# A change to a kernel

A Trainium2 kernel in raw Bass. Each change is traced through the code before it is run; then its result is given, and at the end why.

## The inputs

From the reference program:

~~~python
kernel_name = 'mk_prb_d1_jaxref_r8_17feb4'
~~~

The reference program's inputs, by name, type and shape:

~~~text
L0_attn_x: float32 [4, 512, 256]
L0_attn_W_q: float32 [256, 256]
L0_attn_W_kv: float32 [256, 256]
L0_attn_W_o: float32 [256, 256]
L0_ffn_sw1: float32 [2, 256, 176]
L0_ffn_sb1: float32 [2, 176]
L0_ffn_sw2: float32 [2, 176, 256]
L0_ffn_sb2: float32 [2, 256]
L0_ffn_rw1: float32 [32, 256, 176]
L0_ffn_rb1: float32 [32, 176]
L0_ffn_rw2: float32 [32, 176, 256]
L0_ffn_rb2: float32 [32, 256]
L0_ffn_router_w: float32 [256, 32]
L0_ffn_router_b: float32 [32]
~~~

## The kernel

This version passes the check below. Parts that the changes do not touch are left out, as marked.

~~~python
import numpy as np
from contextlib import ExitStack
import concourse.bass as bass
from concourse import mybir
F32, F16, I32, U16, U8 = mybir.dt.float32, mybir.dt.float16, mybir.dt.int32, mybir.dt.uint16, mybir.dt.uint8
P = 128
B, S, D = 4, 512, 256
TOK = B * S
NT = TOK // P
TB = S // P
KD = D // P
HEADS = 16
HD = D // HEADS
NF = HD // 2
E = 32
NS = 2
EA = E + NS
# ... lines 18 to 22 left out
TABLE = P
NBLK = TABLE - 1
EPS = 1e-5
SC = 16.0
NPROD = 3
GS = 2
NW = EA // GS
assert GS == NS and E % GS == 0
# ... lines 31 to 35 left out
FAR = float(3 << 22)
NONE = -3.0e38
assert (TOK * TOPK + E * (P - 1) + E - TOPK) // P <= NBLK and TABLE % LOAD == 0
C_PIDX = 0
C_TOKID = C_PIDX + 1
C_IDENT = C_TOKID + NT
C_HEADSUM = C_IDENT + P
C_ALL = C_HEADSUM + HEADS
# ... lines 44 to 50 left out
def build(nc, a, out):
# ... lines 52 to 55 left out
    with ctx:
        def sb(name, shape, dt):
            return ctx.enter_context(nc.sbuf_tensor(name, shape, dt))
        def sem(name):
            return ctx.enter_context(nc.semaphore(name))
# ... lines 61 to 63 left out
        XR = sb("XR", [P, NT * D], F32)
# ... lines 65 to 72 left out
        SR = sb("SR", [P, NT * D], F32)
# ... lines 74 to 76 left out
        TR = sb("TR", [P, KD * TOK], F32)
# ... lines 78 to 85 left out
        TE = NT * E
        ROW = E + 2
        prb = cut(TR, 0, TE).rearrange("p (t e) -> p t e", t=NT)
# ... lines 89 to 93 left out
        again = cut(TR, at, TE // 2, F16)
# ... lines 95 to 97 left out
        G1, G2 = GS * KD * HID, GS * 2 * D
        W1 = sb("W1", [P, NW * G1], F32)
        W2 = sb("W2", [P, NW * G2], F32)
        GR = sb("GR", [P, 3 * (G1 + G2)], F32)
        GR_WORDS = 3 * (G1 + G2)
        def raw_first(step):
            slot = step + AHEAD_SLOTS
            return cut(W1, slot * G1, G1) if slot < NW else cut(GR, (slot - NW) * (G1 + G2), G1)
        def raw_second(step):
            slot = step + AHEAD_SLOTS
            words, n = (SH * D, P) if step == NW - 1 else (G2, HC)
            return cut(W2, slot * G2, words, rows=n) if slot < NW else cut(GR, (slot - NW) * (G1 + G2) + G1, words, rows=n)
        w1sh, w1sl = (cut(W1, (NW - 1) * G1 + i * G1 // 2, G1 // 2, F16).rearrange("p (k h) -> p k h", k=KD) for i in range(2))
        w2sh, w2sl = (cut(W2, (NW - 1) * G2 + i * SH * D // 2, SH * D // 2, F16) for i in range(2))
# ... lines 112 to 117 left out
        assert LISTS + 2 * TOPK * D + 4 * S <= (NW - 1) * G1
# ... lines 119 to 137 left out
        ones_s = cut(GR, LASTBUF + TOK // 2, S)
        assert LASTBUF + TOK // 2 + S <= GR_WORDS
        places = [(W1, LISTS), (W1, LISTS + TOPK * D), (GR, TOK // 2), (W2, WHOLE)]
        rows = [cut(*places[r], TOPK * D) for r in range(ROWS)]
        sums = [cut(W1, SPARE + i * D, D) for i in range(2)]
        assert TOK // 2 + TOPK * D <= LASTBUF and WHOLE + TOPK * D <= (NW - 1) * G2
        b2p = [sb(f"b2{h}", [E + NS, D], F16) for h in "hl"]
        aw = [[sb(f"aw{n}{h}", [P, KD, D], F16) for h in "hl"] for n in "qk"]
        bw = [sb(f"bw{h}", [P, NPROD, D], F16) for h in "hl"]
        cf = sb("cf", [P, C_ALL], F32)
        ch = sb("ch", [P, H_ALL], F16)
        rw = sb("rw", [P, KD, E], F32)
        rb = sb("rb", [P, E], F32)
        b1, b1s = (sb(n, [HC, E * 2], F32) for n in ("b1", "b1s"))
        b1sh, b1shs = (sb(n, [P, SH], F32) for n in ("b1sh", "b1shs"))
        b2 = sb("b2", [E + NS, D], F32)
        stats = sb("stats", [P, NT, 6], F32)
        mv = sb("mv", [P, NT, 2], F32)
        std, rstd, rstd1, t16a, t16b = (sb(n, [P, NT], F32) for n in ("std", "rstd", "rstd1", "t16a", "t16b"))
        rwc = sb("rwc", [P, KD, E], F32)
# ... lines 158 to 164 stand in the diff
        slot_h, blk_h = (sb(n, [P, NT, TOPK], F16) for n in ("slot_h", "blk_h"))
        row_of = sb("row_of", [P, NT, TOPK], I32)
        token_of = sb("token_of", [P, TABLE], I32)
        unused = cut(XR, 0, TABLE)
        ebc = sb("ebc", [P, 1], F32)
        experts = sb("experts", [1, TABLE], I32)
        NV = 2 * TB * HEADS
        sv, rv, rvi = (sb(n, [P, NV], F32) for n in ("sv", "rv", "rvi"))
        xs_dram = nc.dram_tensor("xs_dram", [TOK, XROW], U16, kind="Internal").ap()
        y_dram = nc.dram_tensor("y_dram", [NBLK * P, D], F32, kind="Internal").ap()
        ps = [ctx.enter_context(nc.psum_tensor(f"ps{i}", [P, 512], F32)) for i in range(8)]
        ps_x = [ps[i][:, 0:D].bitcast(F16) for i in (0, 1)]
        ps_h = [ps[i][0:HC, 0:2 * P] for i in (2, 3, 6)]
        ps_y = [ps[i][:, 0:D] for i in (4, 5, 7)]
        logits, left = ([ps[at + h][:, 0:NT // 2 * ROW].rearrange("p (t e) -> p t e", e=ROW) for h in range(2)] for at in (4, 0))
        ident32, headsum = cf[:, C_IDENT:C_IDENT + P], cf[:, C_HEADSUM:C_ALL]
        tri, ones16, ident16 = (ch[:, i:i + P] for i in (H_TRI, H_ONES, H_IDENT))
        counting = ch[:, H_COUNT:H_SLOT].rearrange("p (s k) -> p s k", k=TOPK)
        slots = ch[:, H_SLOT:H_NEG]
        minus16 = ch[:, H_NEG:H_ALL]
        s_x = [sem(f"s_x{g}") for g in range(B)]
        s_raw, s_const, s_cf, s_rw = sem("s_raw"), sem("s_const"), sem("s_cf"), sem("s_rw")
        s_sent, s_prod, s_rcp = sem("s_sent"), sem("s_prod"), sem("s_rcp")
        s_one, s_csum, s_rwc, s_again = sem("s_one"), sem("s_csum"), sem("s_rwc"), sem("s_again")
        s_w = [sem(f"s_w{step}") for step in range(NW)]
        s_wh, s_wd = sem("s_wh"), sem("s_wd")
        s_up, s_uh, s_ul = sem("s_up"), sem("s_uh"), sem("s_ul")
        s_ab, s_abs, s_abl = sem("s_ab"), sem("s_abs"), sem("s_abl")
        s_lt, s_lte = sem("s_lt"), sem("s_lte")
        s_xn, s_xh, s_xs, s_xsd = sem("s_xn"), sem("s_xh"), sem("s_xs"), sem("s_xsd")
        s_gs, s_gd, s_xT = sem("s_gs"), sem("s_gd"), sem("s_xT")
        s_d = sem("s_d")
        s_var, s_std, s_ln = sem("s_var"), sem("s_std"), sem("s_ln")
        s_tr, s_xt = sem("s_tr"), sem("s_xt")
        s_log, s_dl, s_exp = sem("s_log"), sem("s_dl"), sem("s_exp")
# ... lines 200 to 202 left out
        s_eb, s_ebr = sem("s_eb"), sem("s_ebr")
        s_lists = sem("s_lists")
        s_bias = sem("s_bias")
        s_hold = sem("s_hold")
        s_g = [sem(f"s_g{r}") for r in range(XRING)]
        s_T, s_X, s_H, s_R, s_C, s_S, s_L, s_Y = (sem("s_" + n) for n in "TXHRCSLY")
        s_yd = [sem(f"s_yd{r}") for r in range(RING)]
        s_acc = sem("s_acc")
        s_r = [sem(f"s_r{r}") for r in range(ROWS)]
        s_row = sem("s_row")
        s_sum, s_add, s_rest = sem("s_sum"), sem("s_add"), sem("s_rest")
        s_gt, s_gtc, s_gtl = sem("s_gt"), sem("s_gtc"), sem("s_gtl")
        s_sp, s_spc = sem("s_sp"), sem("s_spc")
        s_sq, s_nm, s_rt = sem("s_sq"), sem("s_nm"), sem("s_rt")
        s_rv, s_rx, s_ex = sem("s_rv"), sem("s_rx"), sem("s_ex")
        s_p32, s_ph, s_pl = sem("s_p32"), sem("s_ph"), sem("s_pl")
        s_sh, s_shr, s_shh, s_shl = sem("s_sh"), sem("s_shr"), sem("s_shh"), sem("s_shl")
        s_v = sem("s_v")
        s_o = sem("s_o")
        s_out = sem("s_out")
# ... lines 223 to 229 stand in the diff
        N_SMALL = 2 * KD + NPROD
# ... lines 231 to 237 stand in the diff
        def low_done(eng, step):
            if step < PE_STEPS:
                eng.wait_ge(s_ul, 2 * GS * (step + 1))
            else:
                eng.wait_ge(s_wd, 2 * (step + 1 - PE_STEPS))
        def high_done(step):
            return 2 * (step + 1 - PE_STEPS)
        def stored(r):
            return 16 * len(range(r, NBLK, RING))
        def hold(eng, s, value):
            eng.wait_ge(s, value)
            eng.sem_inc(s_hold, 1)
        def small(c):
            return (aw[c // KD], c % KD) if c < 2 * KD else (bw, c - 2 * KD)
        def small_bank(c):
            return ps[(6, 2, 3, 4)[c // 2]][:, c % 2 * D:(c % 2 + 1) * D]
        def unit(u):
            step, part = divmod(u, 2 * GS)
            raw, hi, lo = split(step)[part // GS]
            rows, words = (P, KD * HID) if part < GS else (HC, 2 * D)
            return ps[2 + u % 2][0:rows, 0:words], raw[:, part % GS, :], hi[:, part % GS, :], lo[:, part % GS, :]
        def split(step):
            raw = [raw_first(step), raw_second(step)]
            if step == NW - 1:
                return [(raw[0], cut(W1, step * G1, G1 // 2, F16), cut(W1, step * G1 + G1 // 2, G1 // 2, F16)),
                        (raw[1], w2sh, w2sl)]
            both = [cut(W1, step * G1, G1, F16).rearrange("p (e s n) -> p e s n", e=GS, s=2),
                    cut(W2, step * G2, G2, F16, rows=HC).rearrange("p (e s n) -> p e s n", e=GS, s=2)]
            return [(r.rearrange("p (e n) -> p e n", e=GS), w[:, :, 0, :], w[:, :, 1, :]) for r, w in zip(raw, both)]
# ... lines 267 to 271 left out
        def expert_numbers(engine):
            numbers = []
            def of(blk):
                if blk == len(numbers):
                    numbers.extend(nc.values_load_multi_w_load_instructions(
                        experts[0:1, blk:blk + LOAD], engines=[engine], min_val=0, max_val=E - 1,
                        skip_runtime_bounds_check_because="the table holds the least of a count and E - 1")[1])
                return numbers[blk]
            return of
        def at_byte(t, at, words, dt):
            return t.bitcast(U8)[:, bass.ds(at, words * (4 if dt == F32 else 2))].bitcast(dt)
        with nc.Block() as block:
            @block.sync
            def _(eng):
                for g in range(B):
                    eng.dma_start(xn[:, g * TB:(g + 1) * TB, :],
                                  a["x"][g].rearrange("(t p) d -> p t d", p=P)).then_inc(s_x[g], 16)
                def weights(step):
                    eng.dma_start(raw_first(step), a["w1"][:, step * G1:(step + 1) * G1]).then_inc(s_w[step], 16)
                    eng.dma_start(raw_second(step),
                                  a["w2s"] if step == NW - 1 else a["w2"][:, step * G2:(step + 1) * G2]).then_inc(s_w[step], 16)
                for step in range(PE_STEPS):
                    weights(step)
                for dst, name in zip((*w_raw, f_mat, g_mat), ("wq", "wkv", "woT", "f_mat", "g_mat")):
                    eng.dma_start(dst, a[name]).then_inc(s_raw, 16)
# ... lines 297 to 307 stand in the diff
                                            xs_dram[g * S:(g + 1) * S, 0:2 * D]).then_inc(s_xT, 16)
# ... lines 309 to 314 stand in the diff
                eng.dma_start(acc, a["x"].rearrange("b (t p) d -> p (b t) d", p=P)).then_inc(s_acc, 16)
                with eng.Fori(0, B) as b:
                    for tt in range(TB):
                        t = TB * b + tt
                        hold(eng, s_rest, STORED + TB * b + tt + 1)
                        hold(eng, s_add, TB * b + tt + 1)
                        eng.dma_start(out.rearrange("b s d -> (b s) d")[bass.ds(t * P, P), :],
                                      acc[:, bass.ds(t, 1), :].rearrange("p a d -> p (a d)")).then_inc(s_out, 16)
# ... lines 323 to 340 stand in the diff
                eng.wait_ge(s_lists, 2)
                eng.wait_ge(s_xsd, 16)
                eng.wait_ge(s_gd, 16)
                for blk in range(NBLK):
                    if blk >= XRING:
                        eng.wait_ge(s_Y, blk - XRING + 1)
                    if blk > AHEAD:
                        eng.wait_ge(s_T, blk - AHEAD)
                    eng.indirect_dma_start(
                        out=xg[blk % XRING].bitcast(U16), out_offset=None, in_=xs_dram,
                        in_offset=bass.IndirectOffsetOnAxis(ap=token_of[:, blk:blk + 1], axis=0)).then_inc(s_g[blk % XRING], 16)
                for r in range(RING):
                    eng.wait_ge(s_yd[r], stored(r))
                eng.wait_ge(s_L, NBLK)
                def attention_heard(n):
                    if n == 7:
                        eng.wait_ge(s_nm, 1)
                    elif n == 12:
                        eng.wait_ge(s_ex, 2)
                    elif n == 15:
# ... lines 361 to 404 left out
            def _(eng):
# ... lines 406 to 416 left out
                def unit_high(u):
                    if u % (2 * GS) == 0:
                        eng.wait_ge(s_w[u // (2 * GS)], 32)
                    _, raw, hi, _ = unit(u)
                    eng.activation(hi, raw, ACT.Copy, scale=SC).then_inc(s_uh, 1)
                def unit_low(u):
                    psum, _, _, lo = unit(u)
                    eng.wait_ge(s_up, u + 1)
                    eng.activation(lo, psum, ACT.Copy, scale=SC).then_inc(s_ul, 1)
                def units_split(some):
                    for u in some:
                        unit_high(u)
                        if u >= 1:
                            unit_low(u - 1)
                def small_high(c):
                    w, k = small(c)
                    eng.wait_ge(s_ab, min(c | 1, N_SMALL - 1) + 1)
                    eng.activation(w[0][:, k, :], small_bank(c), ACT.Copy, scale=SC).then_inc(s_abs, 1)
                eng.wait_ge(s_cf, 16)
                eng.activation(warm[:, :], cf[:, C_IDENT:C_IDENT + 1], ACT.Sqrt).then_inc(s_bias, 1)
                def columns_out(c):
                    g, k = c // KD, c % KD
                    eng.wait_ge(s_tr, c + 1)
                    eng.activation(xT32[:, k, g * S:(g + 1) * S], ps[c % 4][:, :], ACT.Copy).then_inc(s_xt, 1)
                def logits_out(g):
                    eng.wait_ge(s_lt, g + 1)
                    eng.activation(log_T[:, g * S:(g + 1) * S], ps[6 + g % 2][0:E, :], ACT.Copy).then_inc(s_lte, 1)
                for g in range(B):
                    for k in range(KD):
                        columns_out(KD * g + k)
                    if 1 <= g < B - 1:
                        logits_out(g - 1)
                eng.wait_ge(s_var, 1)
                eng.activation(std[:, :], t16a[:, :], ACT.Sqrt).then_inc(s_std, 1)
                logits_out(B - 2)
# ... lines 452 to 465 stand in the diff
                def tokens(t):
                    r = t % 3
                    eng.wait_ge(s_oh, 2 * t + 1)
                    if t >= 3:
# ... lines 470 to 486 stand in the diff
                    tokens(t)
                    if t == 2:
                        eng.wait_ge(s_gates, 1)
                        eng.activation(gates_s, gates[:, :, :], ACT.Copy, scale=1.0 / (SC * SC)).then_inc(s_gs, 1)
                        eng.wait_ge(s_gs, 1)
                        eng.dma_start(xs_dram[:, 2 * D:].rearrange("(t p) c -> p t c", p=P),
                                      gates_s.rearrange("p t e -> p (t e)").bitcast(U16).rearrange("p (t e) -> p t e", t=NT)
                                      ).then_inc(s_gd, 16)
                for step in range(PE_STEPS, SOON):
                    high(step)
                def constants_late():
                    low_done(eng, NW - 1)
                    eng.activation(ones_s, ones16[:, 0:1].to_broadcast([P, S]), ACT.Copy).then_inc(s_gtc, 1)
                    eng.activation(gT[0][E:E + NS, :], ones16[E:E + NS, 0:1].to_broadcast([NS, TOK]), ACT.Copy,
                                   scale=SC / NS).then_inc(s_gtc, 1)
                    eng.activation(b2p[0][:, :], b2[:, :], ACT.Copy, scale=SC).then_inc(s_gtc, 1)
                    eng.activation(warm[:, :], cf[:, C_IDENT:C_IDENT + 1], ACT.Sqrt).then_inc(s_bias, 1)
                eng.wait_ge(s_bias, 4)
                eng.wait_ge(s_lists, 2)
                expert = expert_numbers(mybir.EngineType.Activation)
# ... lines 507 to 533 left out
                def spectra_out(b, first=False):
                    if not first:
                        hold(eng, s_v, STEPS * (b - 1) + 5)
                    for c in range(4):
                        dst = (q32, k32)[c // 2][:, c % 2, :]
                        hold(eng, s_sp, 4 * b + c + 1)
                        eng.activation(dst, ps[c][:, :], ACT.Copy, scale=1.0 / (SC * SC)).then_inc(s_spc, 1)
                        hold(eng, s_spc, 4 * b + c + 1)
                        eng.activation(work[c], dst, ACT.Square).then_inc(s_sq, 1)
                def roots(b):
                    hold(eng, s_nm, b + 1)
                    eng.activation(sv[:, :], ps[0][:, 0:NV], ACT.Sqrt).then_inc(s_rt, 1)
                def units(b, chunks):
                    hold(eng, s_shl, SH * b + 1)
                    for c in chunks:
                        n = SHC[c]
                        hold(eng, s_sh, SH * b + c + 1)
                        eng.activation(h32s[0:n, c, :], ps[6 + c % 2][0:n, :], ACT.Relu,
# ... lines 552 to 566 left out
                spectra_out(0, first=True)
# ... lines 568 to 572 left out
                with eng.Fori(0, B - 1) as b:
# ... lines 574 to 580 left out
                products_high(B - 1)
            @block.vector
            def _(eng):
                n_d = [0]
                def own(ins):
                    ins.then_inc(s_d, 1)
                    n_d[0] += 1
                    eng.wait_ge(s_d, n_d[0])
                eng.memset(ones32, 1.0 / D).then_inc(s_one, 1)
                own(eng.memset(ones_e[:, :], 1.0))
                for h in range(2):
                    eng.memset(logits[h][:, :, E:ROW], NONE).then_inc(s_sent, 1)
                for t in range(NT):
                    if t == 2 * TB:
                        eng.wait_ge(s_csum, 1)
                        for k in range(KD):
                            eng.scalar_tensor_tensor(rwc[:, k, :], ps[7][:, 0:E], -1.0, rw[:, k, :],
                                                     ALU.mult, ALU.add).then_inc(s_rwc, 1)
                    eng.wait_ge(s_x[t // TB], 16)
                    eng.bn_stats(stats[:, t, :], xn[:, t, :]).then_inc(s_ln, 1)
                for t in range(NT):
                    eng.wait_ge(s_ln, t + 1)
                    eng.bn_aggr(mv[:, t, :], stats[:, t, :]).then_inc(s_ln, 1)
                eng.wait_ge(s_ln, 2 * NT)
                eng.tensor_scalar(t16a[:, :], mv[:, :, 1], EPS, None, ALU.add).then_inc(s_var, 1)
                eng.wait_ge(s_std, 1)
                own(eng.reciprocal(t16b[:, :], std[:, :]))
                own(eng.tensor_tensor(t16b[:, :], t16b[:, :], t16a[:, :], ALU.mult))
                own(eng.tensor_tensor(t16b[:, :], t16b[:, :], std[:, :], ALU.add))
# ... lines 610 to 620 stand in the diff
                for h in range(2):
                    eng.tensor_tensor(logits[h][:, :, 0:E], logits[h][:, :, 0:E],
                                      rstd1[:, halves[h]].unsqueeze(2).to_broadcast([P, HALF, E]), ALU.mult).then_inc(s_top, 1)
                for h in range(2):
                    eng.wait_ge(s_top, h + 1)
                    eng.tensor_tensor(logits[h][:, :, 0:E], logits[h][:, :, 0:E],
                                      rb[:, :].unsqueeze(1).to_broadcast([P, HALF, E]), ALU.add).then_inc(s_top, 1)
                for t in range(NT):
                    if t % HALF == 0:
                        eng.wait_ge(s_top, 3 + t // HALF)
                    eng.max(m8[:, t, :], logits[t // HALF][:, t % HALF, 0:E]).then_inc(s_top, 1)
                eng.wait_ge(s_top, 4 + NT)
                own(eng.memset(m8[:, :, TOPK:8], NONE))
                for t in range(NT):
                    eng.match_replace(left[t // HALF][:, t % HALF, :], m8[:, t, :], logits[t // HALF][:, t % HALF, :], NONE).then_inc(s_top, 1)
                for h in range(2):
                    eng.wait_ge(s_top, 4 + NT + (h + 1) * HALF)
                    eng.tensor_scalar(mask[:, halves[h], :], left[h][:, :, 0:E], NONE / 2, None, ALU.is_lt).then_inc(s_mask, 1)
                for h in range(2):
                    eng.tensor_tensor(logits[h][:, :, 0:E], logits[h][:, :, 0:E],
                                      m8[:, halves[h], 0:1].to_broadcast([P, HALF, E]), ALU.subtract).then_inc(s_dl, 1)
                def small_low(c):
                    w, k = small(c)
# ... lines 644 to 651 stand in the diff
                below = ps[1][:, :]
# ... lines 653 to 663 stand in the diff
                own(eng.tensor_tensor(below, pos, below, ALU.add))
                own(eng.scalar_tensor_tensor(rank, below.rearrange("p (e t) -> p t e", e=E), 1.0, mask, ALU.add, ALU.mult))
                for t in range(NT):
                    eng.max(posk[:, t, :], rank[:, t, :]).then_inc(s_top, 1)
                eng.wait_ge(s_top, 4 + 3 * NT)
                place = posk[:, :, 0:TOPK]
                blk_f = ps[0][:, 0:NT * TOPK].rearrange("p (t k) -> p t k", t=NT)
                own(eng.tensor_scalar(blk_f, place, -(P / 2 + 0.5), 1.0 / P, ALU.add, ALU.mult))
                own(eng.tensor_scalar(blk_f, blk_f, FAR, FAR, ALU.add, ALU.subtract))
                eng.tensor_scalar(blk_h[:, :, :], blk_f, 1.0, None, ALU.add).then_inc(s_blk, 1)
                eng.scalar_tensor_tensor(slot_h[:, :, :], blk_f, -float(P), place, ALU.mult, ALU.add).then_inc(s_blk, 1)
                for t in range(NT):
                    r = t % 3
                    if t >= 3:
                        eng.wait_ge(s_tab, TOPK * (t - 2))
                    if t == 0:
                        eng.wait_ge(s_xs, NT)
                    eng.wait_ge(s_blk, 1)
                    eng.tensor_tensor(oh_raw[:, r, :, :], counting, blk_h[:, t, :].unsqueeze(1).to_broadcast([P, P, TOPK]),
                                      ALU.is_equal).then_inc(s_oh, 1)
                    eng.wait_ge(s_blk, 2)
                    eng.tensor_tensor(oh_slot[:, r, :, :], counting, slot_h[:, t, :].unsqueeze(1).to_broadcast([P, P, TOPK]),
                                      ALU.is_equal).then_inc(s_oh, 1)
                    if t == 0:
                        eng.wait_ge(s_prod, 1)
                        own(eng.tensor_reduce(t16a[:, :], gates[:, :, :], AX, ALU.add))
                        eng.reciprocal(t16b[:, :], t16a[:, :]).then_inc(s_rcp, 1)
                    elif t == 3:
                        own(eng.tensor_scalar(row_of[:, :, :], place, 1.0, None, ALU.subtract))
                    elif t == 4:
                        own(eng.tensor_scalar(nblk[:, :], cum[:, :], cf[:, C_PIDX:C_PIDX + 1], None, ALU.is_le))
# ... lines 695 to 702 stand in the diff
                eng.scalar_tensor_tensor(token_of[:, :], ps[7][:, 0:TABLE], -1.0, unused, ALU.add, ALU.add).then_inc(s_lists, 1)
                def low(step):
                    eng.wait_ge(s_wh, high_done(step))
                    for raw, w_hi, w_lo in split(step):
                        eng.scalar_tensor_tensor(w_lo, raw, SC, w_hi, ALU.mult, ALU.subtract).then_inc(s_wd, 1)
                def gates_out(n, bank):
                    raw, cols = ps[bank][0:E, D:2 * D], slice(n * 2 * P, (n + 1) * 2 * P)
                    own(eng.tensor_scalar(gT[0][0:E, cols], raw, SC, None, ALU.mult))
                    eng.scalar_tensor_tensor(gT[1][0:E, cols], raw, SC, gT[0][0:E, cols], ALU.mult, ALU.subtract).then_inc(s_gtl, 1)
                def beside(blk):
                    if blk in LOW_AT:
                        low(LOW_AT[blk])
                    if blk == 52:
                        eng.wait_ge(s_gtc, 3)
                        eng.scalar_tensor_tensor(b2p[1][:, :], b2[:, :], SC, b2p[0][:, :], ALU.mult, ALU.subtract).then_inc(s_gtl, 1)
                def tokens_out(blk):
                    eng.wait_ge(s_T, blk + 1)
                    if blk in PIECE_AT:
                        gates_out(PIECE_AT.index(blk), blk % 2)
                    eng.tensor_copy(xgT[:, blk % RING, :, :].rearrange("p c s -> p (c s)"), ps_x[blk % 2]).then_inc(s_X, 1)
# ... lines 723 to 725 left out
                def units_lo(blk):
                    eng.wait_ge(s_C, blk + 1)
                    eng.tensor_tensor(h_lo[:, blk % RING, :, :], h32[:, blk % RING, :, :], h_hi[:, blk % RING, :, :],
                                      ALU.subtract).then_inc(s_S, 1)
# ... lines 730 to 733 left out
                def attention(b):
                    def needs(n):
                        eng.wait_ge(s_v, STEPS * b + n)
                    def inverse_norms(step):
# ... lines 738 to 742 left out
                        if step == 1:
                            eng.tensor_tensor(rv[:, :], rv[:, :], ps[0][:, 0:NV], ALU.mult).then_inc(s_v, 1)
                        elif step == 2:
                            eng.tensor_tensor(rv[:, :], rv[:, :], sv[:, :], ALU.add).then_inc(s_v, 1)
                        else:
                            eng.reciprocal(rvi[:, :], rv[:, :]).then_inc(s_rv, 1)
                    def normalise(step):
                        eng.wait_ge(s_ex, 2 * b + step + 1)
                        if step == 0:
                            ins = eng.tensor_tensor(kn32, k32, ps[1][:, :].unsqueeze(1).to_broadcast([P, 2, S]), ALU.mult)
                        else:
                            ins = eng.scalar_tensor_tensor(qn32, q32, SC, ps[2][:, :].unsqueeze(1).to_broadcast([P, 2, S]),
                                                           ALU.mult, ALU.mult)
                        ins.then_inc(s_v, 1)
                    def sum_over_time(c):
                        needs(4)
                        eng.tensor_tensor_scan(kc32[:, c, :], ones_s, kn32[:, c, :], 0.0, ALU.mult, ALU.add).then_inc(s_v, 1)
                    def products(step):
                        needs(9 if step == 4 else 7)
                        if step < 2:
                            eng.tensor_tensor(work[4 + step], qn32[:, step, :], kc32[:, 1 - step, :], ALU.mult).then_inc(s_v, 1)
                        elif step < 4:
                            c = step - 2
                            eng.tensor_tensor(prod32[:, c, :], qn32[:, c, :], kc32[:, c, :], ALU.mult).then_inc(s_p32, 1)
                        else:
                            eng.tensor_tensor(prod32[:, 2, :], work[4], work[5], ALU.add).then_inc(s_p32, 1)
                    def units_low(c):
                        n = SHC[c]
                        eng.wait_ge(s_shh, SH * b + c + 1)
                        eng.tensor_tensor(hs_lo[0:n, c, bass.ds(b * S, S)], h32s[0:n, c, :], hs_hi[0:n, c, bass.ds(b * S, S)],
                                          ALU.subtract).then_inc(s_shl, 1)
                    def products_low(c):
                        eng.wait_ge(s_ph, NPROD * b + c + 1)
                        eng.tensor_tensor(p_lo[:, c, bass.ds(b * S, S)], prod32[:, c, :], p_hi[:, c, bass.ds(b * S, S)],
                                          ALU.subtract).then_inc(s_pl, 1)
# ... lines 778 to 783 left out
                def rest(t):
# ... lines 785 to 787 left out
                    eng.scalar_tensor_tensor(tile(t), ps[4 + t % 2][:, 0:D], 1.0 / (SC * SC), tile(t),
                                             ALU.mult, ALU.add).then_inc(s_rest, 1)
                def routed(t, count=TOPK):
# ... lines 791 to 793 left out
                    eng.tensor_reduce(sums[t % 2], rows[t % ROWS][:, 0:count * D].rearrange("p (k d) -> p d k", k=count),
                                      AX, ALU.add).then_inc(s_sum, 1)
# ... lines 796 to 798 left out
                    ins = eng.tensor_tensor(tile(t), sums[t % 2], tile(t), ALU.add)
# ... lines 800 to 805 left out
                    eng.tensor_tensor(tile(t), rows[t % ROWS][:, count * D:], tile(t), ALU.add).then_inc(s_add, 1)
# ... lines 807 to 818 left out
                for b in range(B - 1):
# ... lines 820 to 841 left out
            def _(eng):
                eng.sem_inc(s_rest, STORED)
                eng.sem_inc(s_shl, 1)
                def raw_columns(g):
                    eng.wait_ge(s_x[g], 16)
                    for k in range(KD):
# ... lines 848 to 850 left out
                        for tt in range(TB):
                            ins = eng.transpose(ps[c % 4][:, tt * P:(tt + 1) * P], xn[:, g * TB + tt, k * P:(k + 1) * P], ident32)
                        ins.then_inc(s_tr, 1)
                def raw_logits(g):
# ... lines 855 to 857 left out
                    for k in range(KD):
                        ins = eng.matmul(ps[6 + g % 2][0:E, :], rwc[:, k, :], xT32[:, k, g * S:(g + 1) * S],
                                         start=(k == 0), stop=(k == KD - 1))
                    ins.then_inc(s_lt, 1)
                def logits_back(g):
                    eng.wait_ge(s_lte, g + 1)
                    for t in range(g * TB, (g + 1) * TB):
                        ins = eng.transpose(logits[t // (NT // 2)][:, t % (NT // 2), 0:E], log_T[:, t * P:(t + 1) * P], ident32[0:E, 0:E])
                    return ins
                def small_weights(c):
                    if c == N_EARLY:
                        eng.wait_ge(s_ul, UNITS)
                        eng.wait_ge(s_exp, 1)
                    for k in range(KD):
                        if c < 2 * KD:
                            lhs, m, rhs = w_raw[c // KD], c % KD, f_mat
                        else:
                            lhs, m, rhs = g_mat, c - 2 * KD, w_raw[2]
                        ins = eng.matmul(small_bank(c), lhs[:, k, m * P:(m + 1) * P], rhs[:, k, :],
                                         start=(k == 0), stop=(k == KD - 1))
                    ins.then_inc(s_ab, 1)
# ... lines 879 to 882 left out
                for k in range(KD):
                    ins = eng.matmul(ps[7][:, 0:E], ones32, rw[:, k, :], start=(k == 0), stop=(k == KD - 1))
# ... lines 885 to 888 left out
                raw_logits(0)
                raw_columns(2)
                raw_logits(1)
                logits_back(0)
                raw_columns(3)
                raw_logits(2)
                logits_back(1)
                raw_logits(3)
                logits_back(2)
                logits_back(3).then_inc(s_log, 1)
                def unit_product(u):
                    if u >= 2:
                        eng.wait_ge(s_ul, u - 1)
                    if u % (2 * GS) == 0:
                        eng.wait_ge(s_w[u // (2 * GS)], 32)
                    psum, raw, hi, _ = unit(u)
                    n = raw.shape[0]
                    eng.matmul(psum, ident32[0:n, 0:n], raw, start=True, stop=False)
                    eng.wait_ge(s_uh, u + 1)
                    eng.matmul(psum, minus16[0:n, 0:n], hi, start=False, stop=True).then_inc(s_up, 1)
# ... lines 909 to 926 stand in the diff
                    eng.wait_ge(s_tok, t + 1)
                    for k in range(TOPK):
                        eng.matmul(ps[7][:, 0:P], oh_slot[:, r, :, k], oh_blk[:, r, :, k],
# ... lines 930 to 936 stand in the diff
                    if blk >= 2:
                        eng.wait_ge(s_X, blk - 1)
                    for c in range(4):
                        ins = eng.transpose(ps_x[blk % 2][:, c * P:(c + 1) * P], xg[r][:, c * P:(c + 1) * P], ident16)
                    if blk in PIECE_AT:
                        n = PIECE_AT.index(blk)
                        for half in range(2):
                            ins = eng.transpose(ps[blk % 2][0:E, D + half * P:D + (half + 1) * P], gates[:, 2 * n + half, :], ident32)
                    ins.then_inc(s_T, 1)
                expert = expert_numbers(mybir.EngineType.PE)
                def layer1(blk):
                    r = blk % RING
                    at = expert(blk) * (4 * KD * HID)
                    w1 = {(m, k, part): at_byte(W1[:, :], at + 2 * (part * KD * HID + k * HID + m * HC), HC, F16)
                          for m in range(2) for k in range(KD) for part in range(2)}
                    for ap in w1.values():
                        eng.lower_ap(ap, for_matmul_weights=True)
                    eng.wait_ge(s_X, blk + 1)
                    if blk < E and blk % GS == 0:
                        low_done(eng, blk // GS)
# ... lines 957 to 980 left out
                eng.wait_ge(s_lists, 2)
                eng.wait_ge(s_abl, N_SMALL)
                pipeline([(-3, layer2), (0, layer1), (3, transposes)])
                low_done(eng, NW - 1)
                eng.wait_ge(s_gtl, 1 + PIECES)
                eng.wait_ge(s_xT, 16 * B)
                eng.wait_ge(s_R, 2 * NBLK)
                eng.wait_ge(s_Y, NBLK)
                def spectra(b, first=False):
                    if not first:
                        eng.wait_ge(s_rv, b)
                        eng.wait_ge(s_v, STEPS * (b - 1) + 5)
                    for c in range(4):
                        if not first:
# ... lines 995 to 997 left out
                        for k in range(KD):
                            for wp, xp in ((w[0], xT_hi), (w[0], xT_lo), (w[1], xT_hi)):
                                ins = eng.matmul(ps[c][:, :], wp[:, k, m * P:(m + 1) * P], xp[:, k, bass.ds(b * S, S)],
# ... lines 1001 to 1003 left out
                def shared_units(b, chunks, first=False):
                    for c in chunks:
                        if not (first and c < 2):
# ... lines 1007 to 1009 left out
                        for k in range(KD):
                            for wp, xp in ((w1sh, xT_hi), (w1sh, xT_lo), (w1sl, xT_hi)):
                                ins = eng.matmul(ps[6 + c % 2][0:SHC[c], :], wp[:, k, units], xp[:, k, bass.ds(b * S, S)],
# ... lines 1013 to 1015 left out
                def norms(b):
                    eng.wait_ge(s_sq, 4 * b + 4)
                    for n in range(2):
                        for tt in range(TB):
                            at = (n * TB + tt) * HEADS
                            for c in range(2):
                                ins = eng.matmul(ps[0][:, at:at + HEADS], work[2 * n + c][:, tt * P:(tt + 1) * P], headsum,
                                                 start=(c == 0), stop=(c == 1))
                    ins.then_inc(s_nm, 1)
                def spread(b):
                    for j, n in enumerate((1, 0)):
                        eng.wait_ge(s_rx, 2 * b + j + 1)
                        for tt in range(TB):
                            ins = eng.transpose(ps[1 + j][:, tt * P:(tt + 1) * P], rvx[:, n, tt * P:(tt + 1) * P], ident32)
                        ins.then_inc(s_ex, 1)
                def second_layers(b, tiles):
                    eng.wait_ge(s_pl, NPROD * b + NPROD)
                    eng.wait_ge(s_shl, SH * b + SH + 1)
                    for tt in tiles:
# ... lines 1035 to 1042 left out
                        for j, (lhs, rhs) in enumerate(parts):
                            ins = eng.matmul(ps[4 + tt % 2][:, 0:D], lhs, rhs, start=(j == 0), stop=(j == len(parts) - 1))
                        ins.then_inc(s_o, 1)
                for b in range(2):
                    spectra(b, first=b == 0)
                    shared_units(b, (0, 1), first=b == 0)
# ... lines 1049 to 1063 left out
                with eng.Fori(0, B - 2) as b:
                    batch(b)
                batch(B - 2, last=True)
                second_layers(B - 1, range(TB))
# ... lines 1068 to 1100 left out
def kernel(**inputs):
# ... lines 1102 to 1125 left out
    out = nc.dram_tensor("out", (B, S, D), F32, kind="ExternalOutput").ap()
# ... lines 1127 to 1129 left out
~~~

## The check

Each version is built for the chip and then run in the instruction-level simulator with its race detector on. The run must end, and the outputs must be finite and agree with the reference within bounds. A version can fail by a data race, a semaphore race, a deadlock, NaN or inf, wrong values, a read of memory that it has not written, or a refusal by the build. The simulator fills memory that was never written with NaN and refuses most reads of bytes that still belong to an earlier tile.

## Change 1, to the kernel above

~~~diff
--- before.py
+++ after.py
@@ -158,7 +158,7 @@
         warm = sb("warm", [P, 1], F32)
         gates = sb("gates", [P, NT, E], F32)
         m8 = sb("m8", [P, NT, 8], F32)
-        cnt, nblk, cum, first = (sb(n, [P, E], F32) for n in ("cnt", "nblk", "cum", "first"))
+        nblk, cum, first = (sb(n, [P, E], F32) for n in ("nblk", "cum", "first"))
         ones_e = sb("ones_e", [P, E], F32)
         posk = sb("posk", [P, NT, 8], F32)
         blk_f = sb("blk_f", [P, NT, TOPK], F32)
@@ -223,7 +223,7 @@
         AHEAD = 4
         PIECES = NT // 2
         PIECE_AT = [56 + 7 * n for n in range(PIECES)]
-        XT_AT = [6 + 8 * g for g in range(B)]
+        XT_AT = [18 + 7 * g for g in range(B)]
         STEPS = 9
         STORED = 2
         N_RAW, N_CONST = 5, 6
@@ -231,7 +231,8 @@
         PE_STEPS, SOON = 2, 4
         UNITS = 2 * GS * PE_STEPS
         N_EARLY = 2
-        FIRST_LOADS = 9
+        FIRST_LOADS, EARLY_LOADS = 9, 12
+        LOAD_AT = {3 * n: EARLY_LOADS + n for n in range(NW - EARLY_LOADS)}
         LOW_AT = {1 + 23 * n // 10: SOON + n for n in range(NW - SOON)}
         HIGH_AT = {max(0, blk - 2): step for blk, step in LOW_AT.items()}
         assert all(blk < GS * step for blk, step in LOW_AT.items()) and len(HIGH_AT) == NW - SOON
@@ -297,11 +298,10 @@
                 for step in range(PE_STEPS, FIRST_LOADS):
                     weights(step)
                 eng.wait_ge(s_gd, 16)
-                for step in range(FIRST_LOADS, NW - 1):
+                for step in range(FIRST_LOADS, EARLY_LOADS):
                     weights(step)
                 eng.wait_ge(s_csum, 1)
                 eng.wait_ge(s_ab, N_SMALL)
-                weights(NW - 1)
                 eng.wait_ge(s_xsd, 16)
                 def xT_out(g):
                     eng.dma_start_transpose(xT[:, :, g * S:(g + 1) * S].bitcast(U16),
@@ -309,6 +309,8 @@
                 for blk in range(NBLK):
                     if blk in XT_AT:
                         xT_out(XT_AT.index(blk))
+                    if blk in LOAD_AT:
+                        weights(LOAD_AT[blk])
                     eng.wait_ge(s_Y, blk + 1)
                     eng.dma_start(y_dram[blk * P:(blk + 1) * P, :], yb[:, blk % RING, :]).then_inc(s_yd[blk % RING], 16)
                 eng.wait_ge(s_L, NBLK)
@@ -323,18 +325,22 @@
                 eng.wait_ge(s_out, 16 * NT)
             @block.gpsimd
             def _(eng):
-                eng.wait_ge(s_xn, NT)
-                for g in range(B):
+                def rows_low(g):
                     t = slice(g * TB, (g + 1) * TB)
                     eng.wait_ge(s_xh, g + 1)
                     eng.tensor_tensor(xs[:, t, 1, :], xn[:, t, :], xs[:, t, 0, :], ALU.subtract).then_inc(s_xs, TB)
-                    if g == 0:
-                        eng.wait_ge(s_log, 1)
-                        eng.memset(again, 1.0).then_inc(s_again, 1)
-                        eng.wait_ge(s_again, 1)
-                        eng.memset(again.rearrange("p (e t) -> p e t", e=E)[:, :, 0], 0.0).then_inc(s_again, 1)
+                eng.wait_ge(s_xn, NT // 2)
+                eng.wait_ge(s_log, 1)
+                eng.memset(again, 1.0).then_inc(s_again, 1)
+                eng.wait_ge(s_again, 1)
+                eng.memset(again.rearrange("p (e t) -> p e t", e=E)[:, :, 0], 0.0).then_inc(s_again, 1)
+                rows_low(0)
+                rows_low(1)
+                eng.wait_ge(s_xn, NT)
                 eng.wait_ge(s_exp, 2)
                 eng.tensor_tensor(gates[:, :, :], prb[:, :, :], mask, ALU.mult).then_inc(s_prod, 1)
+                rows_low(2)
+                rows_low(3)
                 eng.wait_ge(s_rcp, 1)
                 eng.tensor_tensor(gates[:, :, :], gates[:, :, :], t16b[:, :].unsqueeze(2).to_broadcast([P, NT, E]),
                                   ALU.mult).then_inc(s_gates, 1)
@@ -452,14 +458,22 @@
                 logits_out(B - 1)
                 eng.wait_ge(s_bias, 1)
                 eng.activation(warm[:, :], cf[:, C_IDENT:C_IDENT + 1], ACT.Exp).then_inc(s_bias, 1)
-                for g in range(B):
+                def rows_high(g):
                     t = slice(g * TB, (g + 1) * TB)
                     eng.wait_ge(s_xn, (g + 1) * TB)
                     eng.activation(xs[:, t, 0, :], xn[:, t, :], ACT.Copy).then_inc(s_xh, 1)
-                    if g == 0:
-                        eng.wait_ge(s_log, 1)
-                    if g < GS:
-                        units_split(range(2 * g, 2 * g + 2))
+                HALF = NT // 2
+                rows_high(0)
+                eng.wait_ge(s_log, 1)
+                units_split(range(2))
+                rows_high(1)
+                units_split(range(2, 2 * GS))
+                for h in range(2):
+                    eng.wait_ge(s_dl, h + 1)
+                    eng.activation(prb[:, h * HALF:(h + 1) * HALF, :], logits[h][:, :, 0:E], ACT.Exp).then_inc(s_exp, 1)
+                unit_low(2 * GS - 1)
+                rows_high(2)
+                rows_high(3)
                 eng.wait_ge(s_const, 16 * N_CONST)
                 eng.activation(b1s[:, :], b1[:, :], ACT.Copy, scale=SC).then_inc(s_bias, 1)
                 eng.activation(b1shs[:, :], b1sh[:, :], ACT.Copy, scale=SC / NS).then_inc(s_bias, 1)
@@ -470,17 +484,16 @@
                         eng.wait_ge(s_tab, TOPK * (t - 2))
                     eng.activation(oh_blk[:, r, :, :], oh_raw[:, r, :, :], ACT.Copy,
                                    scale=cf[:, C_TOKID + t:C_TOKID + t + 1]).then_inc(s_tok, 1)
-                HALF = NT // 2
                 for c in range(N_EARLY):
                     small_high(c)
-                for h in range(2):
-                    eng.wait_ge(s_dl, h + 1)
-                    eng.activation(prb[:, h * HALF:(h + 1) * HALF, :], logits[h][:, :, 0:E], ACT.Exp).then_inc(s_exp, 1)
+                for u in range(2 * GS, UNITS):
+                    unit_high(u)
+                    if u > 2 * GS:
+                        unit_low(u - 1)
+                unit_low(UNITS - 1)
                 eng.wait_ge(s_xs, NT)
                 eng.dma_start(xs_dram[:, 0:2 * D].rearrange("(t p) c -> p t c", p=P),
                               xs.rearrange("p t h d -> p t (h d)").bitcast(U16)).then_inc(s_xsd, 16)
-                units_split(range(2 * GS, UNITS))
-                unit_low(UNITS - 1)
                 for c in range(N_EARLY, N_SMALL):
                     small_high(c)
                 for t in range(NT):
@@ -610,11 +623,13 @@
                 own(eng.reciprocal(rstd[:, :], t16b[:, :]))
                 own(eng.tensor_scalar(rstd1[:, :], rstd[:, :], 2.0, None, ALU.mult))
                 own(eng.tensor_scalar(rstd[:, :], rstd[:, :], 2.0 * SC, None, ALU.mult))
-                for t in range(NT):
+                def normalised(t):
                     eng.wait_ge(s_tr, KD * (t // TB + 1))
                     eng.tensor_scalar(xn[:, t, :], xn[:, t, :], mv[:, t, 0:1], rstd[:, t:t + 1],
                                       ALU.subtract, ALU.mult).then_inc(s_xn, 1)
                 HALF = NT // 2
+                for t in range(HALF):
+                    normalised(t)
                 halves = [slice(h * HALF, (h + 1) * HALF) for h in range(2)]
                 eng.wait_ge(s_log, 1)
                 eng.wait_ge(s_const, 16 * N_CONST)
@@ -644,8 +659,8 @@
                     eng.wait_ge(s_abs, min(c | 1, N_SMALL - 1) + 1)
                     eng.scalar_tensor_tensor(w[1][:, k, :], small_bank(c), SC, w[0][:, k, :],
                                              ALU.mult, ALU.subtract).then_inc(s_abl, 1)
-                for c in range(N_EARLY):
-                    small_low(c)
+                for t in range(HALF, NT):
+                    normalised(t)
                 eng.wait_ge(s_cnt, 1)
                 eng.wait_ge(s_again, 2)
                 upto = ps[0][:, :]
@@ -653,11 +668,12 @@
                 upto_et = upto.rearrange("p (e t) -> p e t", e=E)
                 eng.wait_ge(s_mask, 2)
                 own(eng.tensor_tensor_scan(upto, again, upto, 0.0, ALU.mult, ALU.add))
-                own(eng.tensor_scalar(nblk[:, :], upto_et[:, :, NT - 1], P / 2 - 0.5, 1.0 / P, ALU.add, ALU.mult))
-                own(eng.tensor_scalar(nblk[:, :], nblk[:, :], FAR, None, ALU.add))
-                own(eng.tensor_scalar(nblk[:, :], nblk[:, :], FAR, 1.0, ALU.subtract, ALU.max))
-                own(eng.tensor_tensor_scan(cum[:, :], ones_e[:, :], nblk[:, :], 0.0, ALU.mult, ALU.add))
-                own(eng.tensor_tensor(first[:, :], cum[:, :], nblk[:, :], ALU.subtract))
+                nblk_p = ps[7][:, 0:E]
+                own(eng.tensor_scalar(nblk_p, upto_et[:, :, NT - 1], P / 2 - 0.5, 1.0 / P, ALU.add, ALU.mult))
+                own(eng.tensor_scalar(nblk_p, nblk_p, FAR, None, ALU.add))
+                own(eng.tensor_scalar(nblk_p, nblk_p, FAR, 1.0, ALU.subtract, ALU.max))
+                own(eng.tensor_tensor_scan(cum[:, :], ones_e[:, :], nblk_p, 0.0, ALU.mult, ALU.add))
+                own(eng.tensor_tensor(first[:, :], cum[:, :], nblk_p, ALU.subtract))
                 own(eng.scalar_tensor_tensor(pos.rearrange("p (e t) -> p e t", e=E), first[:, :].unsqueeze(2).to_broadcast([P, E, NT]),
                                              float(P), upto_et, ALU.mult, ALU.add))
                 eng.wait_ge(s_cnt, 2)
@@ -695,8 +711,8 @@
                         own(eng.tensor_reduce(first[:, 0:1], nblk[:, :], AX, ALU.add))
                         eng.tensor_scalar(ebc[:, :], first[:, 0:1], float(E - 1), None, ALU.min).then_inc(s_eb, 1)
                 eng.wait_ge(s_ebr, 1)
-                eng.tensor_copy(experts[:, :], ps[6][0:1, 0:TABLE]).then_inc(s_lists, 1)
-                for c in range(N_EARLY, N_SMALL):
+                eng.tensor_copy(experts[:, :], ps[5][0:1, 0:TABLE]).then_inc(s_lists, 1)
+                for c in range(N_SMALL):
                     small_low(c)
                 eng.wait_ge(s_tab, NT * TOPK)
                 own(eng.tensor_scalar(unused, ps[7][:, 0:TABLE], 0.0, cf[:, C_TOKID:C_TOKID + 1], ALU.is_equal, ALU.mult))
@@ -909,18 +925,17 @@
                 eng.wait_ge(s_const, 16 * N_CONST)
                 for u in range(2 * GS):
                     unit_product(u)
-                eng.wait_ge(s_raw, 16 * N_RAW)
-                for c in range(N_EARLY):
-                    small_weights(c)
                 eng.wait_ge(s_mask, 2)
                 mask_et = mask.rearrange("p t e -> p e t")
                 eng.matmul(ps[0][:, :], ones16, mask_et, start=True, stop=True).then_inc(s_cnt, 1)
                 eng.matmul(ps[1][:, :], tri, mask_et, start=True, stop=True).then_inc(s_cnt, 1)
+                eng.wait_ge(s_raw, 16 * N_RAW)
+                for c in range(N_EARLY):
+                    small_weights(c)
                 for u in range(2 * GS, UNITS):
                     unit_product(u)
                 for c in range(N_EARLY, N_SMALL):
                     small_weights(c)
-                eng.wait_ge(s_abl, N_EARLY)
                 for t in range(NT):
                     r = t % 3
                     eng.wait_ge(s_oh, 2 * (t + 1))
@@ -930,7 +945,8 @@
                                    start=(t == 0 and k == 0), stop=(t == NT - 1 and k == TOPK - 1)).then_inc(s_tab, 1)
                     if t == NT - 4:
                         eng.wait_ge(s_eb, 1)
-                        eng.matmul(ps[6][0:1, 0:TABLE], ebc[:, :], ident32, start=True, stop=True).then_inc(s_ebr, 1)
+                        eng.wait_ge(s_exp, 2)
+                        eng.matmul(ps[5][0:1, 0:TABLE], ebc[:, :], ident32, start=True, stop=True).then_inc(s_ebr, 1)
                 def transposes(blk):
                     r = blk % XRING
                     eng.wait_ge(s_g[r], 16 * (blk // XRING + 1))
~~~

### Trace

1. The hunks, in order.
- H1: drops the SBUF tensor `cnt`.
- H2: `XT_AT` becomes 18, 25, 32, 39.
- H3: `EARLY_LOADS = 12`. With NW = 34/2 = 17, `LOAD_AT` = {0:12, 3:13, 6:14, 9:15, 12:16}.
- H4, H5 (sync): steps 12 to 16 load inside the block loop; `s_w`, W1, W2, GR.
- H6 (gpsimd): the `again` memsets come first, and the `gates` product sits between `rows_low(1)` and `rows_low(2)`; `s_xn`, `s_xh`, `s_xs`, `s_exp`, `s_prod`.
- H7, H8 (ACT): both Exp move ahead of `rows_high(2)`, `unit_low(3)` is explicit, and units 4 to 7 come before the `xs_dram` store.
- H9, H10 (DVE): `normalised` is split in halves, and the early `small_low` calls are removed.
- H11: `nblk_p = ps[7][:, 0:E]` replaces SBUF `nblk`.
- H12: `experts` is read from ps[5], and `small_low` runs over all c late.
- H13 (PE): count matmuls come before `small_weights(0..1)`, and the wait on `s_abl` is removed.
- H14: the expert matmul goes to ps[5], behind `s_exp >= 2`.

2. H1: `cnt` appears in no printed line. `nblk` is now first written at `t == 4` by `tensor_scalar(nblk, cum, ...)`, before its reduce. Closed.

3. Late loads: are raw slots free when they are loaded? `raw_first(step)` uses `slot = step + AHEAD_SLOTS`. The GR size `3 * (G1 + G2)` suggests 3, but the defining line is left out. With 3, steps 12 and 13 land in W slots 15 and 16, and steps 14 to 16 land in GR buffers 0 to 2. Those bytes are written later, by `high` and `low` of later steps, so later loading does not meet them. Whether GR or W slots alias something live in the block loop depends on lines left out. The old `weights(NW - 1)` stood behind `s_csum` and `s_ab`, and those waits remain ahead of the loop.

4. Can the late loads deadlock? `LOW_AT` key for step 4+n is 1 + 23n//10: step 12 at 19, 13 at 21, 14 at 24, 15 at 26, 16 at 28. `HIGH_AT` is two less: 17, 19, 22, 24, 26. The load of step 16 is issued at blk 12 after `s_Y >= 12`, that of step 12 before any `s_Y` wait. Blocks 0 to 11 need only `low_done` of steps 0 to 5, which were loaded early. No cycle.

5. `XT_AT` moved later. The reader waits `s_xT >= 16 * B` after the pipeline, and the largest key, 39, is below NBLK = 127. All four transposes are still issued from sync, one stream.

6. The front-end order, run for deadlock. N_SMALL = 7, UNITS = 8.
- ACT: `rows_high(0)` needs `s_xn >= 4` and `rows_high(1)` needs 8; DVE gives both before its top-k.
- `units_split(range(2))` and `range(2, 4)` run highs 0 to 3 and lows 0 to 2. PE `unit_product(3)` needs `s_ul >= 2` and `s_uh >= 4`, both given.
- Exp needs `s_dl`, which DVE gives before `normalised(8..15)`. `rows_high(2)` and `rows_high(3)` then find `s_xn` 12 and 16.
- PE gives `s_cnt` after `s_mask >= 2`, then `s_ab` 1 and 2, so `small_high(0..1)` proceed.
- `unit_product(4)` needs `s_ul >= 3` and `s_uh >= 5`; `unit_product(5)` needs `s_ul >= 4`, given by the explicit `unit_low(3)`. Lows 4 to 6 come in the loop and 7 after it: 8 increments in order, none doubled because of `u > 2 * GS`.
- Late `small_low(c)` waits on `s_abs`, which ACT gives before `tokens`.
No cycle is found.

7. Gpsimd. `s_xs` rises by 4 four times to 16. The product waits `s_exp >= 2`. Exp h follows `s_dl >= h + 1`, and the DVE mask writes are issued before the `s_dl` ops. That relation is unchanged. `rows_low(g)` reads xn behind `s_xh >= g + 1`, which followed `s_xn`. The `again` memset stays behind `s_log >= 1`.

8. Bank ps[6]. `small_bank(0)` and `small_bank(1)` stay live until late `small_low`. The expert matmul moved to ps[5] for that reason. Pipeline `ps_h` uses ps[6] only after `eng.wait_ge(s_abl, N_SMALL)`. DVE reads follow `s_abs >= 2`, so ACT is done with the bank. PE's write follows the ACT read `logits_out(2)` through `s_lte`.

9. Bank ps[5] holds `logits[1]`. Its last reader is Exp h=1, and the new `eng.wait_ge(s_exp, 2)` closes the overwrite. DVE's subtract precedes it through `s_dl`. The copy to `experts` waits `s_ebr`. `small_bank(6)` is ps[4], written behind `s_exp >= 1`.

10. Bank ps[7], the new `nblk_p`. Earlier users: the column-sum matmul, read by DVE into `rwc` behind `s_csum`; `raw_logits(1)` and `(3)`, read by ACT. `logits_back(3)` waits `s_lte >= 4`, then gives `s_log`, which DVE waits on. So those accesses precede the first `nblk_p` write. Each `nblk_p` op is wrapped in `own`. The next PE write is the table matmul, behind `s_oh >= 2 * (t + 1)`, raised by DVE ops issued after `own(cum - nblk_p)` completed. It carries `start=True` at t=0, k=0 and overwrites columns 0 to 127. Ordered.

11. Legality of those ops. The Trainium skill, "PSUM — Partial Sum Buffer", allows a VectorE instruction at most one tensor input from PSUM and only 4-byte writes there. The first op reads `upto_et` alone; the scan reads `ones_e` (SBUF) with `nblk_p`; the subtract reads `cum` (SBUF) with `nblk_p`. All are fp32, so each is legal.

12. The count matmuls overwrite ps[0] and ps[1], which hold `left`. `s_mask >= 2` covers the mask ops that read them, and each of those waited for its `match_replace` group. The waits are unchanged.

13. Moved Exp writes `prb` in TR, where `xT32` has the matching size. `s_log` follows `raw_logits(3)` on PE, whose matmuls complete in program order, and `s_lte >= 4` proves it complete. Exp follows `s_dl`, which follows `s_log`.

14. Same-engine hazards on ACT. `unit_low(3)` writes W2 step 0 low from ps[3], behind `s_up >= 4`. `unit_product(5)` reuses ps[3] behind `s_ul >= 4`. The `xs_dram` store waits `s_xs >= 16`, which covers the highs through `s_xh`.

15. Does late `small_low` expose anything else? It writes `aw` and `bw` lows, separate tensors, read after `s_abl >= N_SMALL`. The removed `s_abl >= N_EARLY` wait guarded ps[6] for the expert matmul, which has left that bank. `w_raw` is read behind `s_raw`, still ahead of `small_weights`. Later `normalised` writes xn before `oh_raw` work, which waits `s_xs >= NT`; `unused` in XR follows that too.

16. Weighing. No printed line shows a cycle, an unordered access or an illegal operand. The riskiest new access in view is DVE's use of ps[7] as `nblk_p`, closed by `s_log` before it and `s_oh` after it. The open risk is aliasing of the late weight loads into GR and W slots, decided by lines left out. The forecast is a pass.

Verdict before the run: it passes the check (chance of passing: 72 in 100).

### Result

The version passed the check. It also gave the right result on a Trainium2 chip.

## Why change 1 passed

A near version failed with a data race:

~~~text
PsumBankConflict: PSUM bank conflict (core 0): DVE WRITE(ps5) and the earlier Activation READ(ps5) both use PSUM bank 5, partitions 0-31, and nothing orders them: the earlier instruction is Activation instruction #34 and engine DVE is only synchronized with Activation instructions through #31.
Prior Instruction I-1472 : ACT Activation wait:S[s_dl]>=2 out=[dt.float32@TR_set+256:[[4096, 128], [1, 256]]] in=[dt.float32@ps5_set:[[512, 128], [34, 8], [1, 32]], 0, 1, 0] func=ActivationFunctionType.Exp  update:S[s_exp]++1
[cut]
~~~

From that version to this one:

~~~diff
--- before.py
+++ after.py
@@ -669,5 +669,5 @@
                 eng.wait_ge(s_mask, 2)
                 own(eng.tensor_tensor_scan(upto, again, upto, 0.0, ALU.mult, ALU.add))
-                nblk_p = ps[5][:, D + E:D + 2 * E]
+                nblk_p = ps[7][:, 0:E]
                 own(eng.tensor_scalar(nblk_p, upto_et[:, :, NT - 1], P / 2 - 0.5, 1.0 / P, ALU.add, ALU.mult))
                 own(eng.tensor_scalar(nblk_p, nblk_p, FAR, None, ALU.add))
@@ -712,5 +712,5 @@
                         eng.tensor_scalar(ebc[:, :], first[:, 0:1], float(E - 1), None, ALU.min).then_inc(s_eb, 1)
                 eng.wait_ge(s_ebr, 1)
-                eng.tensor_copy(experts[:, :], ps[5][0:1, D + P:D + P + TABLE]).then_inc(s_lists, 1)
+                eng.tensor_copy(experts[:, :], ps[5][0:1, 0:TABLE]).then_inc(s_lists, 1)
                 for c in range(N_SMALL):
                     small_low(c)
@@ -946,5 +946,6 @@
                     if t == NT - 4:
                         eng.wait_ge(s_eb, 1)
-                        eng.matmul(ps[5][0:1, D + P:D + P + TABLE], ebc[:, :], ident32, start=True, stop=True).then_inc(s_ebr, 1)
+                        eng.wait_ge(s_exp, 2)
+                        eng.matmul(ps[5][0:1, 0:TABLE], ebc[:, :], ident32, start=True, stop=True).then_inc(s_ebr, 1)
                 def transposes(blk):
                     r = blk % XRING
~~~

The change moves the block counts from SBUF `nblk` into PSUM as `nblk_p`, and the bank is the weak point. The deciding rule comes from the message and from the Trainium skill, "PSUM — Partial Sum Buffer": two engines on one bank and quadrant need an ordering, even at disjoint columns.

The near version set `nblk_p = ps[5][:, D + E:D + 2 * E]`, columns 288 to 319, clear of the 272 columns of `logits[1]`. The bank is still read by the Exp behind `s_dl >= 2`, I-1472 in the message. DVE raises `s_dl` but has no wait on that Exp before this write. The DVE write is cut from the message; it is likely the first `tensor_scalar(nblk_p, ...)`.

The passing line is `nblk_p = ps[7][:, 0:E]`. ACT's last read there, `logits_out(B - 1)`, precedes `s_lte >= 4`, then `s_log`, which DVE waits on. PE's table matmul follows `s_oh`, raised after the last `own` that reads `nblk_p`.

The expert matmul still writes ps[5], now behind `eng.wait_ge(s_exp, 2)`. A version without that wait alone is not run; `s_eb` likely implies it through `s_prod`.

The trace in hindsight. Step 10 decided it: `nblk_p` in ps[7], ordered by `s_log` before and `s_oh` after.

Step 4 is false in "Blocks 0 to 11 need only `low_done` of steps 0 to 5": DVE's `beside` also runs `low` at `LOW_AT` keys 1, 3, 5, 7, 10, which are steps 4 to 8. These load before the loop, so the no-cycle finding stands.

Step 3 is false for GR in "Those bytes are written later, by `high` and `low` of later steps": `split` puts highs and lows only in W1 and W2, so this holds for W slots 15 and 16 and not for GR buffers 0 to 2. Step 3 also guessed `AHEAD_SLOTS` as 3 from the size of GR, since its defining line is left out. Step 13 placed `xT32` in TR, and step 15 placed `xn` and `oh_raw`, without printed definitions. The pass settles the doubt of steps 3 and 16 about late loads aliasing live GR or W bytes.

To carry over. When a change moves a scratch value into PSUM, list every other engine's access to that whole bank, not just those columns, and find the wait that orders the last one before the new write and the next one after its last read.
